# Layer-0 edge weights moved to a PSUM bank of their own and read there by VectorE, with a shorter ring of aggregation banks; layer-2 slot ownership rebalanced

A Trainium2 kernel in raw Bass, reviewed for correctness before it was run.

## The reference

~~~python
import numpy as np
import jax
import jax.numpy as jnp
def _softmax(x, axis=-1):
    return jax.nn.softmax(x, axis=axis)
def _gelu(x):
    return jax.nn.gelu(x, approximate=True)
def _silu(x):
    return jax.nn.silu(x)
def _sigmoid(x):
    return jax.nn.sigmoid(x)
def _layernorm(x, axis=-1, eps=1e-05):
    m = jnp.mean(x, axis=axis, keepdims=True)
    v = jnp.var(x, axis=axis, keepdims=True)
    return (x - m) / jnp.sqrt(v + eps)
def _scatter_add(tgt, idx, src, axis=0):
    return tgt.at[idx].add(src)
def _segment_sum(src, seg, n):
    return jax.ops.segment_sum(src, seg, n)
kernel_name = 'mk_gnn_resnorm_d2_gnn_r32_a4d7d7'
def setup_inputs(seed: int=0):
    np.random.seed(seed)
    _w = jnp.asarray
    def _rec_inputs():
        import jax
        import jax.numpy as jnp
        _gk = jax.random.key(seed)
        x = -0.0003713 + 1 * jax.random.normal(jax.random.fold_in(_gk, 1), (3125, 256), jnp.float32)
        _s = jax.random.randint(jax.random.fold_in(_gk, 2), (25000,), 0, 3125, jnp.int32)
        _d = jax.random.randint(jax.random.fold_in(_gk, 3), (25000,), 0, 3125, jnp.int32)
        _loop = jnp.arange(3125, dtype=jnp.int32)
        src = jnp.concatenate([_s, _d, _loop])
        dst = jnp.concatenate([_d, _s, _loop])
        _o = jnp.argsort(dst, stable=True)
        src = src[_o]
        dst = dst[_o]
        edge_attr_3 = -1.09012e-05 + 0.99985 * jax.random.normal(jax.random.fold_in(_gk, 11), (53125, 3), jnp.float32)
        return (x, src, dst, edge_attr_3)
    x, src, dst, edge_attr_3 = _rec_inputs()
    def _L0_gnn_setup():
        import jax, jax.numpy as jnp
        import numpy as np
        N = 50000
        E = 25000
        F_DIM = 256
        H = 4
        C = 64
        SLOPE = 0.2
        def gat_layer(x, src, dst, W, a_src, a_dst, bias, heads, out_ch):
            n = x.shape[0]
            xW = (x @ W).reshape(n, heads, out_ch)
            alpha_s = jnp.sum(xW * a_src, axis=-1)
            alpha_d = jnp.sum(xW * a_dst, axis=-1)
            e = jax.nn.leaky_relu(alpha_s[src] + alpha_d[dst], SLOPE)
            m = jax.ops.segment_max(e, dst, num_segments=n)
            w = jnp.exp(e - m[dst])
            z = jax.ops.segment_sum(w, dst, num_segments=n)
            alpha = w / z[dst]
            out = jax.ops.segment_sum(xW[src] * alpha[:, :, None], dst, num_segments=n)
            return out.reshape(n, heads * out_ch) + bias
        key = jax.random.key(seed)
        ks = jax.random.split(key, 11)
        s = 0.05
        return {'x': jax.random.normal(ks[0], (N, F_DIM), jnp.float32), 'edge_index': jax.random.randint(ks[1], (2, E), 0, N), 'W1': jax.random.normal(ks[2], (F_DIM, H * C), jnp.float32) * s, 'a_src1': jax.random.normal(ks[3], (H, C), jnp.float32) * s, 'a_dst1': jax.random.normal(ks[4], (H, C), jnp.float32) * s, 'b1': jnp.zeros((H * C,), jnp.float32), 'W2': jax.random.normal(ks[5], (H * C, F_DIM), jnp.float32) * s, 'a_src2': jax.random.normal(ks[6], (1, F_DIM), jnp.float32) * s, 'a_dst2': jax.random.normal(ks[7], (1, F_DIM), jnp.float32) * s, 'b2': jnp.zeros((F_DIM,), jnp.float32)}
    _L0_gnn_all = _L0_gnn_setup()
    _L0_gnn_in = {k: v for k, v in _L0_gnn_all.items() if k in ('W1', 'a_src1', 'a_dst1', 'b1', 'W2', 'a_src2', 'a_dst2', 'b2')}
    del _L0_gnn_all
    def _L1_gnn_setup():
        import jax, jax.numpy as jnp
        import numpy as np
        N = 50000
        E = 12500
        IN = 256
        H = 8
        D = 32
        EF = 3
        key = jax.random.key(seed)
        ks = jax.random.split(key, 8)
        x = jax.random.normal(ks[0], (N, IN), dtype=jnp.float32)
        edge_index = jax.random.randint(ks[1], (2, E), 0, N, dtype=jnp.int64)
        edge_attr = jax.random.normal(ks[2], (E, EF), dtype=jnp.float32)
        W = jax.random.normal(ks[3], (H * D, IN), dtype=jnp.float32) * np.float32(np.sqrt(2.0 / (IN + H * D)))
        a_src = jax.random.normal(ks[4], (H, D), dtype=jnp.float32) * np.float32(np.sqrt(2.0 / (H + D)))
        a_dst = jax.random.normal(ks[5], (H, D), dtype=jnp.float32) * np.float32(np.sqrt(2.0 / (H + D)))
        edge_W = jax.random.normal(ks[6], (H * D, EF), dtype=jnp.float32) * np.float32(np.sqrt(2.0 / (EF + H * D)))
        edge_b = jnp.zeros((H * D,), dtype=jnp.float32)
        bias = jnp.zeros((H * D,), dtype=jnp.float32)
        return {'x': x, 'W': W, 'a_src': a_src, 'a_dst': a_dst, 'edge_W': edge_W, 'edge_b': edge_b, 'bias': bias, 'edge_attr': edge_attr, 'edge_index': edge_index}
    _L1_gnn_all = _L1_gnn_setup()
    _L1_gnn_in = {k: v for k, v in _L1_gnn_all.items() if k in ('W', 'a_src', 'a_dst', 'edge_W', 'edge_b', 'bias')}
    del _L1_gnn_all
    return {'x': x, 'src': src, 'dst': dst, 'edge_attr_3': edge_attr_3, 'L0_gnn_W1': _L0_gnn_in['W1'], 'L0_gnn_a_src1': _L0_gnn_in['a_src1'], 'L0_gnn_a_dst1': _L0_gnn_in['a_dst1'], 'L0_gnn_b1': _L0_gnn_in['b1'], 'L0_gnn_W2': _L0_gnn_in['W2'], 'L0_gnn_a_src2': _L0_gnn_in['a_src2'], 'L0_gnn_a_dst2': _L0_gnn_in['a_dst2'], 'L0_gnn_b2': _L0_gnn_in['b2'], 'L1_gnn_W': _L1_gnn_in['W'], 'L1_gnn_a_src': _L1_gnn_in['a_src'], 'L1_gnn_a_dst': _L1_gnn_in['a_dst'], 'L1_gnn_edge_W': _L1_gnn_in['edge_W'], 'L1_gnn_edge_b': _L1_gnn_in['edge_b'], 'L1_gnn_bias': _L1_gnn_in['bias']}
def reference(x, src, dst, edge_attr_3, L0_gnn_W1, L0_gnn_a_src1, L0_gnn_a_dst1, L0_gnn_b1, L0_gnn_W2, L0_gnn_a_src2, L0_gnn_a_dst2, L0_gnn_b2, L1_gnn_W, L1_gnn_a_src, L1_gnn_a_dst, L1_gnn_edge_W, L1_gnn_edge_b, L1_gnn_bias):
    import jax
    import jax.numpy as jnp
    def _L0_gnn_ref(x, edge_index, W1, a_src1, a_dst1, b1, W2, a_src2, a_dst2, b2):
        import jax, jax.numpy as jnp
        import numpy as np
        N = 50000
        E = 25000
        F_DIM = 256
        H = 4
        C = 64
        SLOPE = 0.2
        def gat_layer(x, src, dst, W, a_src, a_dst, bias, heads, out_ch):
            n = x.shape[0]
            xW = (x @ W).reshape(n, heads, out_ch)
            alpha_s = jnp.sum(xW * a_src, axis=-1)
            alpha_d = jnp.sum(xW * a_dst, axis=-1)
            e = jax.nn.leaky_relu(alpha_s[src] + alpha_d[dst], SLOPE)
            m = jax.ops.segment_max(e, dst, num_segments=n)
            w = jnp.exp(e - m[dst])
            z = jax.ops.segment_sum(w, dst, num_segments=n)
            alpha = w / z[dst]
            out = jax.ops.segment_sum(xW[src] * alpha[:, :, None], dst, num_segments=n)
            return out.reshape(n, heads * out_ch) + bias
        loop = jnp.arange(N)
        src = jnp.concatenate([edge_index[0], loop])
        dst = jnp.concatenate([edge_index[1], loop])
        h = jax.nn.elu(gat_layer(x, src, dst, W1, a_src1, a_dst1, b1, H, C))
        return gat_layer(h, src, dst, W2, a_src2, a_dst2, b2, 1, F_DIM)
    def _L1_gnn_ref(x, W, a_src, a_dst, edge_W, edge_b, bias, edge_attr, edge_index):
        import jax, jax.numpy as jnp
        import numpy as np
        N = 50000
        E = 12500
        IN = 256
        H = 8
        D = 32
        EF = 3
        n = x.shape[0]
        h = (x @ W.T).reshape(n, H, D)
        src, dst = (edge_index[0], edge_index[1])
        h_src = h[src]
        h_dst = h[dst]
        alpha = jnp.einsum('ehd,hd->eh', h_src, a_src) + jnp.einsum('ehd,hd->eh', h_dst, a_dst)
        enc = jax.nn.relu(edge_attr @ edge_W.T + edge_b).reshape(-1, H, D)
        alpha = alpha + jnp.sum(enc * h_dst, axis=-1)
        alpha = jnp.where(alpha >= 0, alpha, 0.2 * alpha)
        amax = jax.ops.segment_max(alpha, dst, num_segments=n)
        ex = jnp.exp(alpha - amax[dst])
        denom = jax.ops.segment_sum(ex, dst, num_segments=n)
        attn = ex / jnp.maximum(denom[dst], 1e-10)
        out = jax.ops.segment_sum(h_src * attn[..., None], dst, num_segments=n)
        return out.reshape(n, H * D) + bias
    edge_index = jnp.stack([src, dst])
    x = _layernorm(x + _L0_gnn_ref(x, edge_index, L0_gnn_W1, L0_gnn_a_src1, L0_gnn_a_dst1, L0_gnn_b1, L0_gnn_W2, L0_gnn_a_src2, L0_gnn_a_dst2, L0_gnn_b2), axis=-1)
    x = _layernorm(x + _L1_gnn_ref(x, L1_gnn_W, L1_gnn_a_src, L1_gnn_a_dst, L1_gnn_edge_W, L1_gnn_edge_b, L1_gnn_bias, edge_attr_3, edge_index), axis=-1)
    return x
_drawn_inputs = setup_inputs
def setup_inputs(seed=0):
    import zlib
    import numpy as np
    out = dict(_drawn_inputs(seed))
    spreads = {'L0_gnn_b1': (0.0, 0.1),
     'L0_gnn_b2': (0.0, 0.1),
     'L1_gnn_edge_b': (0.0, 0.1),
     'L1_gnn_bias': (0.0, 0.1)}
    factors = {'L0_gnn_a_src1': 2.816, 'L0_gnn_a_dst1': 8.0, 'L0_gnn_a_src2': 8.0, 'L0_gnn_a_dst2': 31.93}
    for name, (base, spread) in spreads.items():
        noise = np.random.default_rng([zlib.crc32(name.encode()), seed]).standard_normal(out[name].shape)
        drawn = base * np.exp(spread * noise) if base else spread * noise
        out[name] = jnp.asarray(drawn.astype(out[name].dtype))
    for name, factor in factors.items():
        out[name] = (out[name] * factor).astype(out[name].dtype)
    return out
~~~

## The kernel before

This version passed the check below.

Parts that the change does not touch are left out, as marked.

~~~python
from contextlib import ExitStack
import concourse.bass as bass
from concourse import mybir
F32 = mybir.dt.float32
I32 = mybir.dt.int32
BF16 = mybir.dt.bfloat16
ALU = mybir.AluOpType
ACT = mybir.ActivationFunctionType
AX = mybir.AxisListType
P = 128
N = 3125
D = 256
E = 53125
BLOCKS = -(-N // P)
FULL = N // P
REST = N - FULL * P
TILES = -(-E // P)
SLOTS = TILES + BLOCKS - 1
B = 11
K = SLOTS // B
BPAD = 12
Q = SLOTS // 4
BIG = 1.0e30
FAR = 200000.0
RING = 3
EPS = 1e-5
SLOPE = 0.2
SEED = 4
GATHERS = ((0, 4), (4, 8), (8, B))
FACES = ((0, 2), (2, 4), (4, 6), (6, 8), (8, 10), (10, B))
G = len(FACES)
assert SLOTS == B * K and SLOTS == 4 * Q and Q <= P
HEADS = (4, 1, 8)
CH = tuple(D // h for h in HEADS)
COLS = (CH[0] + 2, CH[1] + 2, CH[2] + 1)
VALS = tuple(h * c for h, c in zip(HEADS, COLS))
ROW = tuple(v + h for v, h in zip(VALS, HEADS))
VMAX, RMAX = max(VALS), max(ROW)
SELF = (True, True, False)
META = tuple(h + 3 for h in HEADS)
EARLY = (1, 1, 4)
HOTS = ((0, 6), (6, B))
OWNER = ("AVAAVAAVAAV", "VAAAAAAAAAA", "VVVAPAPAPAP")
OWN = tuple({e: tuple(s for s in range(B) if o[s] == e) for e in "VAP"} for o in OWNER)
LEAD = (3, 2, 2)
TROW = 8
XPART = 4
PAIRS = (BLOCKS + 1) // 2
READY = (range(0, 8), range(8, 14), range(14, 20), range(20, BLOCKS))
NR = len(READY)
BIASED = 11
LATE = B // 2
FIRST = 3
AHEAD = 11
PEN_F, PEN_B, PEN_L, PEN_R, START = range(5)
AT = (
    dict(tops2=1, links=3, finish=5, mask=6, scores=7, tops=10, hot=4, load=5,
         link=5, exp=7, weights=8, hotT=(3, 4), copy=8,
         endsT=2, cols=4, weightsT=7, hotP=(1, 2), adst=6, scoresT=9),
    dict(tops2=0, links=1, finish=5, mask=6, scores=7, tops=10, hot=3, load=8,
         link=2, exp=7, weights=7, hotT=(0, 1), copy=7,
         endsT=1, cols=4, weightsT=7, hotP=(0, 1), adst=5, scoresT=8),
    dict(links=2, finish=5, mask=10, scores=5, tops=10, hot=7, load=7,
         link=3, exp=6, weights=8, hotT=(2, 6), copy=9,
         endsT=1, cols=4, weightsT=7, hotP=(1, 5), adst=3, scoresT=8),
)
def faces(k):
    if k == 0:
        late = ((6, 0), (7, 1), (8, 2), (9, 3), (10, 4), (10, 5))
        return [(i, 2, i) for i in range(G)] + [(p, 3, i) for p, i in late]
    return [(p, k + 3, i) for i, p in enumerate((0, 2, 4, 6, 8, 9))] if k + 3 < K else []
class Batch:
    def __init__(self, j, u):
        self.j, self.u = (j + u // RING), u % RING
        self.k = self.j * RING + self.u
    def after(self, n):
        return Batch(self.j, self.u + n)
def gat_kernel(nc, x, src, dst, edge_attr, w1, as1, ad1, b1, w2, as2, ad2, b2, w3, as3, ad3, edge_w, edge_b, b3, out):
    ctx = ExitStack()
    with ctx:
        def sb(name, shape, dt=F32):
            return ctx.enter_context(nc.sbuf_tensor(name, shape, dt))
        def dram(name, shape, dt=F32):
            return nc.dram_tensor(name, shape, dt, kind="Internal").ap()
        def sem(name):
            return ctx.enter_context(nc.semaphore(name))
# ... lines 87 to 114 left out
        seg = sb("seg", [8 * B, P])
        expT = sb("expT", [8 * B, 2, P])
        runs = sb("runs", [1, 2, 8 * (B + 1)])
        linkrow = sb("linkrow", [1, 2, 8 * B])
        rise = sb("rise", [1, 8])
        drop = sb("drop", [1, 8])
        scale = sb("scale", [2, 8])
        wgt = sb("wgt", [P, RING, 8 * B])
        prod = sb("prod", [P, 2, 2 * D])
        dots = sb("dots", [P, RING, 8, B])
        wts = [sb(f"wts{l}", [P, 2, D + 2 * HEADS[l]]) for l in range(3)]
        bias = sb("bias", [P, 3, D])
        edgew3 = sb("edgew3", [30, D], BF16)
        ident = sb("ident", [P, P])
        identb = sb("identb", [P, P], BF16)
        pidx = sb("pidx", [P, 1])
# ... lines 131 to 135 left out
        def tile(*shape):
# ... lines 137 to 140 left out
            t = flat[:, at[0] - n:at[0]]
            if len(shape) == 1:
                return t
            return t.rearrange("p (u c) -> p u c", u=shape[0]) if len(shape) == 2 else t.rearrange(
                "p (u c n) -> p u c n", u=shape[0], c=shape[1])
        qz = qzr[:, :].rearrange("p (i b h) -> p i b h", i=3, b=BLOCKS)
# ... lines 147 to 161 left out
        def part(at, n, p=Q):
            return late[0:p, at:at + n]
        flg = part(0, 4 * 5 * P).rearrange("p (c t e) -> p c t e", c=4, t=5)
        attr_g = part(2560, 1536).rearrange("p (c e j) -> p c e j", c=4, j=3)
# ... lines 166 to 176 left out
        avec = [a.rearrange("p (i c) -> p i c", i=2) for a in avec]
        dst_all = sums[:, 0:TILES].bitcast(I32)
        dst_allf = sums[:, TILES:2 * TILES]
        dead = sums[:, 2 * TILES:3 * TILES]
        slot_gt = sums[0:BLOCKS - 1, 1248:1248 + K * BPAD]
        slot_gt2 = sums[0:BLOCKS - 1, 1728:1728 + SLOTS]
        siota = sums[0:BLOCKS - 1, 2168:2168 + K * BPAD]
        siota2 = sums[0:BLOCKS - 1, 2648:2648 + SLOTS]
        counts = sums[:, 3088:3088 + 2 * (BLOCKS - 1)].rearrange("p (i b) -> p i b", i=2)
        bounds = sums[:, 3224:3224 + BLOCKS - 1]
        bound = sums[0:BLOCKS - 1, 3250:3251]
        within = sums[0:BLOCKS - 1, 3251:3252]
        misc = sums[:, 3140:3220]
        lastx, firstx = sums[0:Q, 3188:3193], sums[0:Q, 3196:3201]
        beside = sums[0:Q, 3204:3212].rearrange("p (t c) -> p t c", t=2)
        wide_id = sums[:, 6212:6212 + 3 * P]
        tail_i = sums[0:1, 3300:3300 + 2 * P].bitcast(I32)
        tail_f = sums[0:1, 3600:3600 + 3 * P]
        car1 = sums[0:Q, 5700:6212].rearrange("p (c e) -> p c e", c=4)
        w3in = sums[:, 4000:4000 + 2 * D].rearrange("p (c n) -> p c n", c=2)
        wprod = sums[:, 4600:4600 + 2 * D].rearrange("p (c n) -> p c n", c=2)
        bank = [ctx.enter_context(nc.psum_tensor(f"bank{i}", [P, 512], F32)) for i in range(8)]
        ps_hot, ps_T, ps_e = bank[0], bank[1], bank[2]
        ps_hotb = [[bank[i][:, :].bitcast(BF16) for i in two] for two in ((0, 7), (0, 7), (0, 0))]
        AD, WT, QT, FAC = 0, 264, 352, 440
        ps_left, ps_right = ps_T[0:1, 256:256 + 8 * (B + 1)], ps_T[0:1, 352:352 + 8 * B]
        ps_col = ps_T[0:8 * B, 440:442]
        ps_sum = ([bank[i] for i in (3, 4, 5, 6)], [bank[i] for i in (3, 4, 5, 6)], [bank[i] for i in (3, 4)])
        ps_enc = bank[5]
        ps_hdst = [bank[i] for i in (6, 7)]
        ps_yT = [[bank[i] for i in two] for two in ((3, 4), (0, 7), (0, 7))]
        ps_y = [[bank[i] for i in two] for two in ((5, 6), (1, 2), (1, 2))]
        names = (
            "hot hotp hotT "
            "ad sc1 sc2 sc3 sc "
            "scT scp top0 topf top "
            "endp runl runr "
            "link col seg1 seg "
            "rdrop rrise rscale fac resc "
            "diff exp mask wp w fresh "
            "mulv mula mulp agg add "
            "facep encp enc prod dot "
            "yTp yT yp tval tad biased "
            "h1 h2 h3 "
            "selfq selfz selfr selfm selfx selfa e5 e6 e7 ex e8 "
            "self2 sum stat aggr std rst shf scl norm norm2").split()
        ev = {n: sem("ev_" + n) for n in names}
        s_passed = {}
        s_x = [sem(f"s_x{i}") for i in range(FULL // XPART)]
        s_pad = sem("s_pad")
        s_w = sem("s_w")
        s_late = sem("s_late")
        s_apad = sem("s_apad")
        s_avec = [sem(f"s_avec{l}") for l in range(3)]
        s_dst = sem("s_dst")
        s_got = [sem(f"s_got{i}") for i in range(3)]
        s_flag = sem("s_flag")
# ... lines 234 to 244 left out
        def need(eng, name, count):
            if isinstance(count, int) and count <= 0:
                return
            eng.wait_ge(ev[name], count + SEED)
        def need_apart(eng, *waits):
# ... lines 250 to 259 left out
        def done(inst, name):
            return inst.then_inc(ev[name], 1)
        def in_step(*steps, of=range(-BLOCKS, 2 * BLOCKS)):
            for i in of:
# ... lines 264 to 267 left out
        def table_written(eng, l):
            for u in range(TROW):
                eng.wait_ge(s_tab[l][u], 16 * len(range(u, BLOCKS, TROW)))
        def weighted(eng, l, k, s):
            e = OWNER[l][s]
            before = sum(K * len(OWN[i][e]) for i in range(l))
            need(eng, {"V": "mulv", "A": "mula", "P": "mulp"}[e],
                 before + k * len(OWN[l][e]) + OWN[l][e].index(s) + 1)
        def own(l, b):
            if l == 1:
                return selfs[1][:, b, 0:D].unsqueeze(1)
            return selfs[0][:, b, :].rearrange("p (h c) -> p h c", h=HEADS[0])[:, :, 0:CH[0]]
        def blocks_done(l, blocks):
            return l * K * B + TILES + blocks[-1]
        def ready_after(t, s):
            return [g for g, r in enumerate(READY) if r[-1] + 1 < BLOCKS and t.k * B + s + 1 == TILES + r[-1]]
        def sum_bank(l, t, s):
            return ps_sum[l][(t.k * B + s) % len(ps_sum[l])]
        def links_left(t, H):
            return chain[0:1, t.u, 0:H * (B + 1)]
        def links_right(t, H):
            return chain[0:1, t.u, 8 * (B + 1):8 * (B + 1) + H * B]
        def batches(eng, body):
            for k in range(K):
                body(Batch(k // RING, k % RING), K - k)
        def block_regs(eng, tag):
            return [[eng.alloc_register(f"{tag}{u}_{i}") for i in range(B)] for u in range(RING)]
        MARKS = {}
        block = ctx.enter_context(nc.Block())
        @block.vector
        def _(dve):
            s_passed[dve] = sem("s_passed_dve")
            v = nc.vector
            seeded(dve, "hot sc1 sc2 sc3 sc top0 topf top runl runr fresh rdrop seg1 seg diff mask "
                        "resc mulv add prod dot tad biased h3 selfq selfz selfr e5 e6 e7 e8 sum stat aggr rst shf norm")
            regs = block_regs(dve, "blk_dve")
            step = [0]
            def ch(inst):
                step[0] += 1
                inst.then_inc(p_dve, 1)
                dve.wait_ge(p_dve, step[0])
                return step[0]
            def mark(name):
                MARKS[name] = step[0]
            def ones_cols(l):
                H, V, C = HEADS[l], COLS[l], CH[l]
# ... lines 314 to 317 left out
            def products(l):
                H = HEADS[l]
# ... lines 320 to 339 left out
            off = misc[0:BLOCKS - 1, 1:2].bitcast(I32)
            ch(v.scalar_tensor_tensor(off, ps_e[0:BLOCKS - 1, 0:1], float(TILES), within, ALU.mult, ALU.add))
            shl = misc[0:BLOCKS - 1, 2:3].bitcast(I32)
            pos = misc[0:BLOCKS - 1, 3:4]
# ... lines 344 to 360 left out
            for c in range(2):
                ch(v.tensor_copy(wts[2][:, c, 0:D], bank[0][:, c * D:(c + 1) * D]))
            products(2)
            mark("WA_DONE")
# ... lines 365 to 380 left out
            dve.wait_ge(p_pe, 19)
            ch(v.tensor_copy(index_all[:, :], bank[7][:, 0:SLOTS]))
            mark("INDEX_DONE")
            ch(v.tensor_tensor(flg[:, :, START, 1:], key[:, :, 1:], key[:, :, 0:P - 1], ALU.not_equal))
# ... lines 385 to 505 left out
            for l in range(3):
                H, C, V, VV = HEADS[l], CH[l], COLS[l], VALS[l]
# ... lines 508 to 559 left out
                def scores(t, l=l, H=H, VV=VV):
# ... lines 561 to 569 left out
                    else:
                        need(dve, "w", kk)
                    done(v.tensor_reduce(ad, ps_e[:, AD:AD + 24 * B].rearrange("p (s i n) -> p s n i", s=B, i=3)[:, :, 0:n, :],
                                         AX.X, ALU.add), "sc1")
                    need(dve, "sc1", kk + 1)
                    dve.wait_ge(s_rows[l][t.u], (t.j + 1) * (16 * B))
                    if not SELF[l]:
                        done(v.tensor_tensor(sc, rows[:, t.u, :, VV:VV + H], ad[:, :, 0:H], ALU.add), "sc2")
                        return
                    done(v.tensor_copy(score[:, 1, 0:H * B].rearrange("p (h s) -> p s h", h=H), ad[:, :, H:n]), "sc2")
                    done(v.tensor_tensor(sc, rows[:, t.u, :, VV:VV + H], ad[:, :, 0:H], ALU.add), "sc3")
# ... lines 581 to 584 left out
                def tops(t, l=l, H=H):
                    kk = l * K + t.k
                    R = H * B
# ... lines 588 to 599 left out
                def tops2(t, l=l, H=H):
                    kk = l * K + t.k
                    R = H * B
# ... lines 603 to 622 left out
                def finish_tops(t, l=l, H=H):
                    kk = l * K + t.k
                    R = H * B
# ... lines 626 to 630 left out
                                                seg[0:R, :], ALU.add, ALU.max), "seg")
                    need(dve, "seg", kk + 1)
                    need(dve, "wp", kk)
                    n = 2 if SELF[l] else 1
                    done(v.tensor_tensor(expT[0:R, 0:n, :], scoreT[0:R, 0:n, :],
                                         seg[0:R, :].unsqueeze(1).to_broadcast([R, n, P]), ALU.subtract), "diff")
                def mask(t, l=l, H=H):
                    kk = l * K + t.k
                    R = H * B
                    need(dve, "exp", kk + 1)
                    done(v.tensor_tensor(expT[0:R, 1, :], expT[0:R, 1, :], flags[0:R, t.u, START, :], ALU.mult),
                         "mask")
                def rescale(t, left, l=l, H=H, V=V, VV=VV):
                    kk = l * K + t.k
                    if left > 1:
                        need(dve, "ad", kk + 2)
                    need(dve, "fac", kk + 1)
                    need(dve, "w", kk + 1)
                    need(dve, "add", kk * B)
                    b = dve.snap(regs[t.u][0], min_val=0, max_val=BLOCKS - 1)
                    s = sums[:, bass.ds(b * VV, VV)].rearrange("p (h c) -> p h c", h=H)
                    done(v.tensor_tensor(s, s, ps_e[:, FAC:FAC + H].unsqueeze(2).to_broadcast([P, H, V]), ALU.mult),
                         "resc")
                def mul(t, s, l=l, H=H, V=V):
                    need(dve, "w", l * K + t.k + 1)
                    n = V - 1 if SELF[l] else V
                    r = rows[:, t.u, s, 0:H * V].rearrange("p (h c) -> p h c", h=H)[:, :, 0:n]
                    w = wgt[:, t.u, 0:H * B].rearrange("p (h s) -> p h s", h=H)[:, :, s:s + 1]
                    done(v.tensor_tensor(r, r, w.to_broadcast([P, H, n]), ALU.mult), "mulv")
                def add(t, s, l=l, VV=VV):
                    kk = l * K + t.k
                    b = dve.snap(regs[t.u][s], min_val=0, max_val=BLOCKS - 1)
                    a = sums[:, bass.ds(b * VV, VV)]
                    need(dve, "agg", kk * B + s + 1)
                    if s:
                        need(dve, "add", kk * B + s)
                    else:
                        need(dve, "resc", kk + 1)
                    done(v.tensor_tensor(a, a, sum_bank(l, t, s)[:, 0:VV], ALU.add), "add")
                def dot(t, i):
                    n = t.k * G + i
                    lo, hi = FACES[i]
                    w = (hi - lo) * D
                    need(dve, "enc", n + 1)
                    need(dve, "encp", n + 1)
                    done(v.tensor_tensor(prod[:, i % 2, 0:w], prod[:, i % 2, 0:w], ps_hdst[i % 2][:, 0:w], ALU.mult),
                         "prod")
                def dot2(t, i):
                    n = t.k * G + i
                    lo, hi = FACES[i]
                    need(dve, "prod", n + 1)
                    if i == 0:
                        need(dve, "scT", l * K + t.k - 2)
                    done(v.tensor_reduce(dots[:, t.u, :, lo:hi].rearrange("p h s -> p s h"),
                                         prod[:, i % 2, 0:(hi - lo) * D].rearrange("p (s h c) -> p s h c", h=8, c=CH[2]),
# ... lines 686 to 716 left out
                def period(t, left, l=l):
# ... lines 718 to 722 left out
                    for s in range(B):
                        if l == 2 and left > 2 and s == AT[l]["tops"]:
                            tops(n2)
                        if left > 1:
# ... lines 727 to 732 left out
                            if s == AT[l]["mask"] and SELF[l]:
                                mask(n1)
                        if s + LEAD[l] in OWN[l]["V"]:
                            mul(t, s + LEAD[l])
                        if left > 1 and s + LEAD[l] - B in OWN[l]["V"]:
                            mul(n1, s + LEAD[l] - B)
                        if s == AT[l]["hot"]:
# ... lines 740 to 813 left out
                for s in range(LEAD[l]):
                    if s in OWN[l]["V"]:
                        mul(t0, s)
                if l == 2:
# ... lines 818 to 838 left out
        def _(sp):
# ... lines 840 to 884 left out
            for l in range(3):
                H = HEADS[l]
# ... lines 887 to 956 left out
        def _(pool):
# ... lines 958 to 966 left out
            g.iota(bound, [[0, 1]], base=P - int(FAR), channel_multiplier=P,
                   allow_small_or_imprecise_dtypes=True).then_inc(p_pool, 1)
            g.memset(ident[:, :], 0.0).then_inc(p_pool, 1)
            g.memset(tail_f[:, :], 0.0).then_inc(p_pool, 1)
            g.memset(nodes[:, FULL, :], 0.0).then_inc(p_pool, 1)
# ... lines 972 to 1019 left out
            for l in range(3):
# ... lines 1021 to 1045 left out
                def mul(t, s, l=l):
                    H, V = HEADS[l], COLS[l]
                    n = V - 1 if SELF[l] else V
                    need(pool, "w", l * K + t.k + 1)
                    r = rows[:, t.u, s, 0:H * V].rearrange("p (h c) -> p h c", h=H)[:, :, 0:n]
                    w = wgt[:, t.u, 0:H * B].rearrange("p (h s) -> p h s", h=H)[:, :, s:s + 1]
                    done(g.tensor_tensor(r, r, w.to_broadcast([P, H, n]), ALU.mult), "mulp")
                def self_mul(b, l=l):
                    H = HEADS[l]
# ... lines 1055 to 1057 left out
                def self_add(b, l=l):
                    need(pool, ("selfm", "selfx")[l], b + 1)
                    t = own(l, b)
                    a = sums[:, b * VALS[l]:(b + 1) * VALS[l]].rearrange("p (h c) -> p h c", h=HEADS[l])[:, :, 0:CH[l]]
                    done(g.tensor_tensor(t, t, a, ALU.add), ("selfa", "self2")[l])
                def scale2(b):
                    t = sums[:, b * VALS[2]:(b + 1) * VALS[2]].rearrange("p (h c) -> p h c", h=8)[:, :, 0:CH[2]]
                    done(g.tensor_tensor(t, t, zr[:, b, :].unsqueeze(2).to_broadcast([P, 8, CH[2]]), ALU.mult), "scl")
                def finished(i, l=l):
                    if l == 2:
                        need(pool, "selfr", 2 * NR + i + 1)
                        for b in READY[i]:
                            scale2(b)
                        return
                    need(pool, "selfq", l * NR + i + 1)
                    if i == 0:
# ... lines 1074 to 1083 left out
                def period(t, left, l=l):
                    for s in OWN[l]["P"]:
                        mul(t, s)
                    if left > 3:
# ... lines 1088 to 1097 left out
        def _(act):
# ... lines 1099 to 1112 left out
            def clip(b):
                need(act, "e6", b + 1)
                need(act, "ex", b - 2)
                done(a.activation(work3[:, b % 3, :].rearrange("p (h c) -> p h c", h=HEADS[0]), own(0, b), ACT.Relu,
                                  scale=-1.0), "e7")
            def exponent(b):
# ... lines 1119 to 1121 left out
            def turned(l, b):
                base = l * BLOCKS
                need(act, "yp", base + b - 2)
                need(act, "yTp", base + b + 1)
                done(a.copy(yT[:, b % 3, :, :].rearrange("p c n -> p (c n)"), ps_yT[l][b % 2][:, 0:2 * P]), "yT")
            def store(l, b):
                H, C, V, base = HEADS[l], CH[l], COLS[l], l * BLOCKS
                need(act, "yp", base + b + 1)
                if b >= TROW:
                    act.wait_ge(s_tab[l][b % TROW], 16 * (b // TROW))
                row, y = trow[:, b % TROW, :], ps_y[l][b % 2]
                a.copy(ntab[:, b, 0:2 * H], y[:, D:D + 2 * H])
                if l == 2:
                    need(act, "h1", b - TROW + 1)
                    a.copy(hnode3[:, b, 0, :], y[:, 0:D])
                a.copy(row[:, H * V:H * V + H], y[:, D:D + H])
                done(a.copy(row[:, 0:H * V].rearrange("p (h c) -> p h c", h=H)[:, :, 0:C],
                            y[:, 0:D].rearrange("p (h c) -> p h c", h=H)), "tval")
            def deviation(blocks, first):
# ... lines 1141 to 1143 left out
            def split2(b):
                need(act, "h1", b + 1)
                done(a.copy(hnode3[:, b, 1, :], hdiff[:, b % 3, :]), "h2")
            def rows_on(l, of):
                if l == 1:
                    in_step((clip, 4), (exponent, 3), (lambda b: turned(1, b), 1), (lambda b: store(1, b), 0), of=of)
                    return
                for i in of:
                    in_step((lambda b: b % 2 == 0 and deviation(twos[b // 2], 0), 3), (lambda b: turned(2, b), 1),
# ... lines 1153 to 1156 left out
            for l in range(3):
                H, C, V = HEADS[l], CH[l], COLS[l]
# ... lines 1159 to 1177 left out
                def hotT(t, g, l=l):
# ... lines 1179 to 1181 left out
                    need(act, "agg", (kk - 2) * B)
                    done(a.copy(onehot[:, t.u, lo:hi, :].rearrange("p s e -> p (s e)"),
                                ps_hotb[l][g][:, 0:(hi - lo) * P]), "hotT")
                def scores(t, l=l, H=H):
                    kk = l * K + t.k
                    n = 2 if SELF[l] else 1
                    need(act, "scT", kk + 1)
                    done(a.copy(scoreT[0:H * B, 0:n, :].rearrange("p a e -> p (a e)"),
                                ps_T[0:H * B, 0:n * P]), "scp")
                def link(t, l=l, H=H):
                    kk = l * K + t.k
                    need(act, "runr", kk + 1)
                    need(act, "col", kk)
                    to = [linkrow[0:1, i, 0:H * B].rearrange("p (h s) -> p h s", h=H) for i in range(2)]
                    a.copy(to[0], runs[0:1, 0, 0:H * (B + 1)].rearrange("p (h s) -> p h s", h=H)[:, :, 0:B])
                    done(a.copy(to[1][:, :, 0:B - 1], runs[0:1, 1, 0:H * B].rearrange("p (h s) -> p h s", h=H)[:, :, 1:]),
                         "link")
                def rescale(t, l=l, H=H):
                    kk = l * K + t.k
                    need(act, "rdrop", kk + 1)
                    need(act, "rscale", kk)
                    done(a.activation(rise[0:1, 0:H], drop[0:1, 0:H], ACT.Relu), "rrise")
                    need(act, "rrise", kk + 1)
                    need(act, "fac", kk)
                    done(a.activation(scale[0:1, 0:H], rise[0:1, 0:H], ACT.Exp, scale=-1.0), "rscale")
                def expw(t, l=l, H=H):
                    kk = l * K + t.k
                    n = 2 if SELF[l] else 1
                    need(act, "diff", kk + 1)
                    done(a.activation(expT[0:H * B, 0:n, :], expT[0:H * B, 0:n, :], ACT.Exp), "exp")
                def weights(t, l=l, H=H, V=V):
                    kk = l * K + t.k
                    need(act, "wp", kk + 1)
                    if SELF[l]:
                        a.copy(rows[:, t.u, :, 0:H * V].rearrange("p s (h c) -> p h s c", h=H)[:, :, :, V - 1],
                               ps_e[:, QT:QT + H * B].rearrange("p (h s) -> p h s", h=H))
                    done(a.copy(wgt[:, t.u, 0:H * B], ps_e[:, WT:WT + H * B]), "w")
                def mul(t, s, l=l, H=H, V=V):
                    need(act, "w", l * K + t.k + 1)
                    n = V - 1 if SELF[l] else V
                    for h in range(H):
                        r = rows[:, t.u, s, h * V:h * V + n]
                        i = a.activation(r, r, ACT.Copy, scale=wgt[:, t.u, h * B + s:h * B + s + 1])
                    done(i, "mula")
                def encode(t, i):
                    n = t.k * G + i
                    w = (FACES[i][1] - FACES[i][0]) * D
                    need(act, "facep", n + 1)
                    need(act, "dot", n - 1)
                    done(a.activation(prod[:, i % 2, 0:w], ps_enc[:, 0:w], ACT.Relu), "enc")
                def period(t, left, l=l):
                    n1, n2 = t.after(1), t.after(2)
                    plan = faces(t.k) if l == 2 else []
                    for s in range(B):
                        if left > 1:
                            if s == AT[l]["link"]:
                                link(n1)
                                rescale(n1)
                            if s == AT[l]["exp"]:
                                expw(n1)
                            if s == AT[l]["weights"]:
                                weights(n1)
                        if left > 2 and s == AT[l]["copy"]:
                            scores(n2)
                        for p, k, i in plan:
                            if p == s:
                                encode(Batch(k // RING, k % RING), i)
                        if s + LEAD[l] in OWN[l]["A"]:
                            mul(t, s + LEAD[l])
                        if left > 1 and s + LEAD[l] - B in OWN[l]["A"]:
                            mul(n1, s + LEAD[l] - B)
                        if left > 2 and s in AT[l]["hotT"]:
# ... lines 1254 to 1293 left out
                for s in range(LEAD[l]):
                    if s in OWN[l]["A"]:
                        mul(t0, s)
                if l == 2:
# ... lines 1298 to 1311 left out
        def _(pe):
# ... lines 1313 to 1317 left out
            def boundaries():
                pe.wait_ge(p_dve, MARKS["COUNT_DONE"])
                m.matmul(ps_hot[0:BLOCKS - 1, 0:TILES], counts[:, 0, :], dst_allf, start=True, stop=True).then_inc(p_pe, 1)
                m.matmul(ps_e[0:BLOCKS - 1, 0:1], counts[:, 1, :], ones[:, :], start=True, stop=True).then_inc(p_pe, 1)
            def slot_blocks():
                pe.wait_ge(p_dve, MARKS["GT_DONE"])
# ... lines 1324 to 1327 left out
            def turn_w3():
                pe.wait_ge(p_dve, MARKS["TILE_DONE"])
                pe.wait_ge(s_w, 32)
                for c in range(2):
                    for o in range(2):
                        m.transpose(bank[0][:, c * D + o * P:c * D + (o + 1) * P], w3in[:, o, c * P:(c + 1) * P],
                                    ident[:, :]).then_inc(p_pe, 1)
            def neighbours():
                pe.wait_ge(p_pool, 24)
                pe.wait_ge(p_dve, MARKS["KEY_DONE"])
                for i, (near, far, col) in enumerate(((-1, Q - 1, 0), (1, 1 - Q, 1))):
                    edge = (lastx, firstx)[i]
                    o = ps_e[0:Q, 8 + 4 * i:12 + 4 * i]
                    m.matmul(o, wide_id[0:Q, P + near:P + near + Q], edge[:, 1 - col:5 - col], start=True, stop=False
                             ).then_inc(p_pe, 1)
                    m.matmul(o, wide_id[0:Q, P + far:P + far + Q], edge[:, col:4 + col], start=False, stop=True
                             ).then_inc(p_pe, 1)
            def sources():
                pe.wait_ge(p_dve, MARKS["SRC_DONE"])
                for c in range(4):
                    m.transpose(bank[7][:, c * Q:(c + 1) * Q], srcf[:, c, :], ident[0:Q, 0:Q]).then_inc(p_pe, 1)
            between = {4: turn_w3, 15: neighbours, 16: sources}
            boundaries()
            slot_blocks()
            def turn(l, b):
# ... lines 1353 to 1362 left out
                for c in range(2):
                    i = m.transpose(ps_yT[l][b % 2][:, c * P:(c + 1) * P], y[:, c * P:(c + 1) * P], ident[:, :])
                done(i, "yTp")
            def project(l, b):
# ... lines 1367 to 1370 left out
                for c in range(2):
                    i = m.matmul(ps_y[l][b % 2][:, 0:D + 2 * HEADS[l]], yT[:, b % 3, c, :], wts[l][:, c, :],
                                 start=(c == 0), stop=(c == 1))
                done(i, "yp")
# ... lines 1375 to 1378 left out
            for l in range(3):
                H, C, V, VV = HEADS[l], CH[l], COLS[l], VALS[l]
# ... lines 1381 to 1394 left out
                def adst(t, l=l, H=H):
# ... lines 1396 to 1400 left out
                    for s in range(B):
                        b = pe.snap(regs[t.u][s], min_val=0, max_val=BLOCKS - 1)
                        r = m.matmul(ps_e[:, AD + s * 24:AD + (s + 1) * 24], onehotT[:, t.u, s * P:(s + 1) * P],
                                     dtab3[:, bass.ds(b, 1), :, :].rearrange("p a i n -> p (a i n)"),
                                     start=True, stop=True)
                    done(r, "ad")
                def scoresT(t, l=l, H=H):
                    kk = l * K + t.k
                    if not SELF[l]:
                        need(pe, "diff", kk)
                        need(pe, "dot", (t.k + 1) * G)
                        m.matmul(ps_T[0:H * B, 0:P], dots[:, t.u, :, :].rearrange("p h s -> p (h s)"), ident[:, :],
                                 start=True, stop=False)
                        need(pe, "sc2", kk + 1)
                        done(m.matmul(ps_T[0:H * B, 0:P], score[:, 0, 0:H * B], ident[:, :], start=False, stop=True), "scT")
                        return
                    need_apart(pe, ("sc", kk + 1), ("diff", kk))
                    for i in range(2 if SELF[l] else 1):
                        r = m.transpose(ps_T[0:H * B, i * P:(i + 1) * P], score[:, i, 0:H * B], ident[:, :])
                    done(r, "scT")
                def endsT(t, l=l, H=H):
# ... lines 1422 to 1424 left out
                    need(pe, "top", kk + 1)
                    left = ps_left[:, 0:H * (B + 1)].rearrange("p (h s) -> p h s", h=H)
                    m.matmul(left[:, :, 0], ones[0:1, :], runs[0:1, 0, 0:H * (B + 1)].rearrange(
                        "p (h s) -> p h s", h=H)[:, :, B], start=True, stop=True)
                    m.transpose(left[:, :, 1:], top[0:H * B, 2, P - 1:P],
                                ident[0:H * B, 0:H * B])
                    r = m.transpose(ps_right[:, 0:H * B], top[0:H * B, 2, 0:1], ident[0:H * B, 0:H * B])
                    done(r, "endp")
                def cols(t, l=l, H=H):
                    kk = l * K + t.k
                    need_apart(pe, ("link", kk + 1))
                    for i in range(2):
                        r = m.matmul(ps_col[0:H * B, i:i + 1], linkrow[0:1, i, 0:H * B], ones[0:1, :], start=True, stop=True)
                    done(r, "col")
                def factor(t, l=l, H=H):
                    kk = l * K + t.k
                    need(pe, "rscale", kk + 1)
                    need(pe, "resc", kk)
                    need(pe, "w", kk)
                    need(pe, "sc1", kk + 1)
                    m.matmul(ps_e[:, FAC:FAC + H], carry[:, t.u, :], scale[:, 0:H],
                             start=True, stop=True).then_inc(ev["fac"], 1)
                def weightsT(t, l=l, H=H):
                    kk = l * K + t.k
                    need_apart(pe, ("exp", kk + 1), ("w", kk))
                    if l == 2 and 0 < t.k < K - 1:
                        need(pe, "sc1", kk + 2)
                    m_ = m.transpose(ps_e[:, WT:WT + H * B], expT[0:H * B, 0, :], ident[0:H * B, 0:H * B])
                    if SELF[l]:
                        need_apart(pe, ("mask", kk + 1))
                        m_ = m.transpose(ps_e[:, QT:QT + H * B], expT[0:H * B, 1, :], ident[0:H * B, 0:H * B])
                    done(m_, "wp")
                def sum_slot(t, s, l=l, VV=VV):
                    i = (l * K + t.k) * B + s
                    if s == 0:
                        need(pe, "hotT", 2 * (l * K + t.k) + 2)
                    weighted(pe, l, t.k, s)
                    need(pe, "add", i + 1 - len(ps_sum[l]))
                    done(m.matmul(sum_bank(l, t, s)[:, 0:VV], onehot[:, t.u, s, :], rows[:, t.u, s, 0:VV],
                                  start=True, stop=True), "agg")
                def encode(t, i):
                    n = t.k * G + i
                    if i == 0:
                        pe.wait_ge(s_early[2][t.u], (t.j + 1) * 16 * EARLY[2])
                        need(pe, "hot", 2 * K + t.k + 1)
                    need(pe, "enc", n)
                    lo, hi = FACES[i]
                    for s in range(lo, hi):
                        r = m.matmul(ps_enc[:, (s - lo) * D:(s - lo + 1) * D], attrT[:, t.u, s * P:(s + 1) * P],
                                     edgew3[:, :], start=True, stop=True)
                    done(r, "facep")
                    need(pe, "prod", n - 1)
                    for s in range(lo, hi):
                        b = pe.snap(regs[t.u][s], min_val=0, max_val=BLOCKS - 1)
                        for j in range(3):
# ... lines 1480 to 1564 left out
_INS = ("x", "src", "dst", "edge_attr_3", "L0_gnn_W1", "L0_gnn_a_src1", "L0_gnn_a_dst1", "L0_gnn_b1", "L0_gnn_W2",
        "L0_gnn_a_src2", "L0_gnn_a_dst2", "L0_gnn_b2", "L1_gnn_W", "L1_gnn_a_src", "L1_gnn_a_dst", "L1_gnn_edge_W",
        "L1_gnn_edge_b", "L1_gnn_bias")
def kernel(**inputs):
# ... lines 1569 to 1573 left out
    for name in _INS:
        a = np.ascontiguousarray(inputs[name])
        arrays[f"in_{name}"] = a
        args.append(nc.dram_tensor(f"in_{name}", a.shape, mybir.dt.from_np(a.dtype), kind="ExternalInput").ap())
    out = nc.dram_tensor("out", (N, D), F32, kind="ExternalOutput").ap()
    gat_kernel(nc, *args, out)
    r = run_bass_kernel_spmd(nc, [arrays], core_ids=[0])
    return r.results[0]["out"]
~~~

## The change

In the first GAT layer the transposed edge weights get their own PSUM bank (bank 6), so VectorE's row scaling takes them straight from PSUM instead of from the SBUF copy `wgt`. The bank comes from the layer-0 aggregation ring, which shrinks from four banks to three. TensorE is made to wait for the VectorE multiplies of the previous batch before it overwrites the weights. In the third layer one of the eleven row multiplies per batch moves from VectorE to ScalarE to even out the load.

~~~diff
--- before.py
+++ after.py
@@ -39,9 +39,9 @@
 SELF = (True, True, False)
 META = tuple(h + 3 for h in HEADS)
 EARLY = (1, 1, 4)
 HOTS = ((0, 6), (6, B))
-OWNER = ("AVAAVAAVAAV", "VAAAAAAAAAA", "VVVAPAPAPAP")
+OWNER = ("AVAAVAAVAAV", "VAAAAAAAAAA", "VAVAPAPAPAP")
 OWN = tuple({e: tuple(s for s in range(B) if o[s] == e) for e in "VAP"} for o in OWNER)
 LEAD = (3, 2, 2)
 TROW = 8
 XPART = 4
@@ -200,10 +200,14 @@
         ps_hotb = [[bank[i][:, :].bitcast(BF16) for i in two] for two in ((0, 7), (0, 7), (0, 0))]
         AD, WT, QT, FAC = 0, 264, 352, 440
         ps_left, ps_right = ps_T[0:1, 256:256 + 8 * (B + 1)], ps_T[0:1, 352:352 + 8 * B]
         ps_col = ps_T[0:8 * B, 440:442]
-        ps_sum = ([bank[i] for i in (3, 4, 5, 6)], [bank[i] for i in (3, 4, 5, 6)], [bank[i] for i in (3, 4)])
+        ps_sum = ([bank[i] for i in (3, 4, 5)], [bank[i] for i in (3, 4, 5, 6)], [bank[i] for i in (3, 4)])
         ps_enc = bank[5]
+        def weight_bank(l, t):
+            if l == 0:
+                return bank[6][:, 0:HEADS[0] * B]
+            return ps_e[:, WT:WT + HEADS[l] * B]
         ps_hdst = [bank[i] for i in (6, 7)]
         ps_yT = [[bank[i] for i in two] for two in ((3, 4), (0, 7), (0, 7))]
         ps_y = [[bank[i] for i in two] for two in ((5, 6), (1, 2), (1, 2))]
         names = (
@@ -654,9 +658,10 @@
                 def mul(t, s, l=l, H=H, V=V):
                     need(dve, "w", l * K + t.k + 1)
                     n = V - 1 if SELF[l] else V
                     r = rows[:, t.u, s, 0:H * V].rearrange("p (h c) -> p h c", h=H)[:, :, 0:n]
-                    w = wgt[:, t.u, 0:H * B].rearrange("p (h s) -> p h s", h=H)[:, :, s:s + 1]
+                    w = weight_bank(l, t) if l == 0 else wgt[:, t.u, 0:H * B]
+                    w = w.rearrange("p (h s) -> p h s", h=H)[:, :, s:s + 1]
                     done(v.tensor_tensor(r, r, w.to_broadcast([P, H, n]), ALU.mult), "mulv")
                 def add(t, s, l=l, VV=VV):
                     kk = l * K + t.k
                     b = dve.snap(regs[t.u][s], min_val=0, max_val=BLOCKS - 1)
@@ -1214,9 +1219,9 @@
                     need(act, "wp", kk + 1)
                     if SELF[l]:
                         a.copy(rows[:, t.u, :, 0:H * V].rearrange("p s (h c) -> p h s c", h=H)[:, :, :, V - 1],
                                ps_e[:, QT:QT + H * B].rearrange("p (h s) -> p h s", h=H))
-                    done(a.copy(wgt[:, t.u, 0:H * B], ps_e[:, WT:WT + H * B]), "w")
+                    done(a.copy(wgt[:, t.u, 0:H * B], weight_bank(l, t)), "w")
                 def mul(t, s, l=l, H=H, V=V):
                     need(act, "w", l * K + t.k + 1)
                     n = V - 1 if SELF[l] else V
                     for h in range(H):
@@ -1448,9 +1453,11 @@
                     kk = l * K + t.k
                     need_apart(pe, ("exp", kk + 1), ("w", kk))
                     if l == 2 and 0 < t.k < K - 1:
                         need(pe, "sc1", kk + 2)
-                    m_ = m.transpose(ps_e[:, WT:WT + H * B], expT[0:H * B, 0, :], ident[0:H * B, 0:H * B])
+                    if l == 0:
+                        need(pe, "mulv", t.k * len(OWN[0]["V"]))
+                    m_ = m.transpose(weight_bank(l, t), expT[0:H * B, 0, :], ident[0:H * B, 0:H * B])
                     if SELF[l]:
                         need_apart(pe, ("mask", kk + 1))
                         m_ = m.transpose(ps_e[:, QT:QT + H * B], expT[0:H * B, 1, :], ident[0:H * B, 0:H * B])
                     done(m_, "wp")
~~~

## The check

The check is the build for the chip, then a run in the instruction-level simulator with its race detector on. The run must end, and the outputs must be finite and agree with the reference within bounds. The ways it can end:

A. it passes
B. a data race: two accesses to the same memory (SBUF, PSUM or DRAM) that nothing orders, a PSUM bank conflict among them
C. a semaphore race: a wait that different increments can meet, or an increment or clear that is not ordered with a wait and can change what the wait sees
D. deadlock or hang: instructions wait on each other for ever, whether the build finds the cycle, the simulator stops, or the run times out
E. NaN or inf turns up in an output or on the way
F. wrong values: finite, but they differ from the reference by more than the check allows
G. a read of memory that was never written or still holds another tile's data, or an access out of bounds
H. the build refuses the kernel: no space, an operand or instruction that the hardware rules do not allow, or a check of the builder such as low-precision accumulation
I. the chip stops the program with an error

## The review, before the run

The constants come first. `TILES` is 416, `BLOCKS` 25, `SLOTS` 440, `K` 40 and `B` 11. Layer-0 VectorE owns slots 1, 4, 7 and 10, so `len(OWN[0]["V"])` is 4.

**Bank 6 in layer 0.** TensorE writes it in `weightsT`, ScalarE reads it in `weights`, and VectorE reads it in `mul`.
- Write to ScalarE read: `need(act, "wp", kk + 1)`.
- ScalarE read to VectorE reads: `need(dve, "w", ...+ 1)`. The two readers therefore never overlap on the bank. The Trainium skill's PSUM page counts even two reads of one bank and quadrant as a collision.
- Reads to next write: `need_apart(... ("w", kk))` plus `need(pe, "mulv", t.k * len(OWN[0]["V"]))`. VectorE issues 1, 4, 7, 10 of each batch in order, so 4·k increments are exactly all reads of batches 0..k-1.
- Batch 0 asks for 0 and `need` returns at once. The earlier user is `ps_y[0]` (banks 5, 6). Its reads precede the table, the gather, the scores and `exp`, which `weightsT` awaits.
- The later user is layer-1 slot 3, behind layer-1 VectorE multiplies that follow every layer-0 read.

**Deadlock from the new wait.** This place deserves the least trust. TensorE at slot 7 runs `weightsT(n1)` and needs `mul(t, 10)`, which VectorE issues at its slot 7 (`s + LEAD[l]` = 10).
- VectorE first needs `mask(n1)` at slot 6, which hangs on ScalarE's `exp`, and adds through slot 6, which TensorE has already produced.
- `scores` can wait for `w` of n1, which depends on this same `weightsT`. That is a cycle only if `scores` precedes the multiply within slot 7. The shown order is mask, then both `mul` calls, then `hot`. The six omitted lines under `left > 1` fit `tops2`, `links` and `finish`; `scores(n2)` belongs under `left > 2`. No cycle appears.

**Three aggregation banks.** TensorE and VectorE both use `sum_bank`, and the wait is `i + 1 - len(ps_sum[l])`. Slot i thus waits for the add of i-3, the last user of its bank.
- Layer crossing: slot 438 used bank 3 (438 % 3 = 0), and layer-1 slot 440 uses bank 3 again while its `add` wait covers only slots through 436. However, layer-1 slot 0 belongs to VectorE (`"VAAAA..."`). `weighted` waits for a `mulv` that VectorE issues after all layer-0 adds. Slot 441 and bank 4 follow in TensorE order. This is safe.
- Progress: sum slot 3 now needs `add(t, 0)`, hence `resc` and `fac` of t. Layer 2 already needs that by slot 2 with its two banks in the same shared code, so `factor` is issued early enough. With VectorE stopped at slot d, TensorE still reaches slot d+2. The layer-0 VectorE needs (`endsT` 2 for `links` 3, `cols` 4 for `finish` 5, `adst` 6 for `scores` 7, `scoresT` 9 for `tops` 10) lie within that.

**Layer-2 ownership.** `"VAVAPAPAPAP"` has eleven letters. Every count in `weighted` derives from `OWN`.
- ScalarE now does slot 1 in the prologue (`range(LEAD[l])`) and at s = 10 for n1 (10+2-11 = 1), after `weights(n1)` at s = 8. The order 1, 3, 5, 7, 9 matches the index in `OWN`.
- VectorE order is 0, then 2.
- TensorE slot 1 of n1 now waits for the end of ScalarE's period t. The work there (`scores(n2)` at 9, `encode` at 8 and 9, or 10 for k = 0) needs TensorE's period t, not slot 1 of n1.
- The ready group at batch 38, s = 10 comes after the `add` in VectorE's code.

**Checked and safe.**
- Operand rules: the VectorE multiply has one PSUM input, and both inputs start at partition 0. The `[P,4,1]` broadcast resembles the one in `rescale`.
- Unwritten reads: the transpose fills all 128 partitions of columns 0..43.
- Column V-1, written by `weights`, stays outside `n = V - 1`.
- `QT`, `AD` and `FAC` stay in `ps_e` with unchanged waits; layers 1 and 2 keep the old weight location.
- Numerics: the weights have the same fp32 values, read from PSUM instead of from their copy.

Chances: A 0.88, B 0.04, C 0.01, D 0.04, E 0.005, F 0.01, G 0.005, H 0.01, I 0.
Forecast: A

## The result

The version passed the check. It also gave the right result on a Trainium2 chip.

## An earlier try

An earlier version of this change failed with a data race:

~~~text
PsumBankConflict: PSUM bank conflict (core 0): DVE READ(bank6) and the earlier Activation READ(bank6) both use PSUM bank 6, partitions 0-31, and nothing orders them: the earlier instruction is Activation instruction #125 and engine DVE is only synchronized with Activation instructions through #123. Two engines may not access one 2048-byte PSUM bank within the same 32-partition quadrant at the same time, reads included and whether or not their bytes overlap (here partitions 0-127 on Activation and 0-127 on DVE): the bank is one single-ported RAM per partition and the hardware does not arbitrate. On trn2 the NEFF runs to completion and NRT reports TRAINIUM_NC_ERROR_TYPE_PSUM_COLLISION (NRT_EXEC_COMPLETED_WITH_ERR, code 1004), a colliding read can return corrupted data and a colliding Activation or DVE write is mostly dropped; measured for every pairing of a PE write, an Activation read or write and a DVE read or write in one block, clean across quadrants and across banks. Order the two with a semaphore wait, or put them on different banks. (neuron-cc's scheduler fences such pairs, in a pass concourse does not run; Tile serializes the accesses to each PSUM bank.)
[cut]
~~~

From that version to this one:

~~~diff
--- before.py
+++ after.py
@@ -199,19 +199,19 @@
         ps_hot, ps_T, ps_e = bank[0], bank[1], bank[2]
         ps_hotb = [[bank[i][:, :].bitcast(BF16) for i in two] for two in ((0, 7), (0, 7), (0, 0))]
         AD, WT, QT, FAC = 0, 264, 352, 440
         ps_left, ps_right = ps_T[0:1, 256:256 + 8 * (B + 1)], ps_T[0:1, 352:352 + 8 * B]
         ps_col = ps_T[0:8 * B, 440:442]
         ps_sum = ([bank[i] for i in (3, 4, 5)], [bank[i] for i in (3, 4, 5, 6)], [bank[i] for i in (3, 4)])
         ps_enc = bank[5]
         def weight_bank(l, t):
             if l == 0:
-                return bank[6][:, t.k % 2 * HEADS[0] * B:(t.k % 2 + 1) * HEADS[0] * B]
+                return bank[6][:, 0:HEADS[0] * B]
             return ps_e[:, WT:WT + HEADS[l] * B]
         ps_hdst = [bank[i] for i in (6, 7)]
         ps_yT = [[bank[i] for i in two] for two in ((3, 4), (0, 7), (0, 7))]
         ps_y = [[bank[i] for i in two] for two in ((5, 6), (1, 2), (1, 2))]
         names = (
             "hot hotp hotT "
             "ad sc1 sc2 sc3 sc "
             "scT scp top0 topf top "
             "endp runl runr "
@@ -650,19 +650,19 @@
                         need(dve, "ad", kk + 2)
                     need(dve, "fac", kk + 1)
                     need(dve, "w", kk + 1)
                     need(dve, "add", kk * B)
                     b = dve.snap(regs[t.u][0], min_val=0, max_val=BLOCKS - 1)
                     s = sums[:, bass.ds(b * VV, VV)].rearrange("p (h c) -> p h c", h=H)
                     done(v.tensor_tensor(s, s, ps_e[:, FAC:FAC + H].unsqueeze(2).to_broadcast([P, H, V]), ALU.mult),
                          "resc")
                 def mul(t, s, l=l, H=H, V=V):
-                    need(dve, "wp" if l == 0 else "w", l * K + t.k + 1)
+                    need(dve, "w", l * K + t.k + 1)
                     n = V - 1 if SELF[l] else V
                     r = rows[:, t.u, s, 0:H * V].rearrange("p (h c) -> p h c", h=H)[:, :, 0:n]
                     w = weight_bank(l, t) if l == 0 else wgt[:, t.u, 0:H * B]
                     w = w.rearrange("p (h s) -> p h s", h=H)[:, :, s:s + 1]
                     done(v.tensor_tensor(r, r, w.to_broadcast([P, H, n]), ALU.mult), "mulv")
                 def add(t, s, l=l, VV=VV):
                     kk = l * K + t.k
                     b = dve.snap(regs[t.u][s], min_val=0, max_val=BLOCKS - 1)
                     a = sums[:, bass.ds(b * VV, VV)]
@@ -1449,19 +1449,19 @@
                     need(pe, "sc1", kk + 1)
                     m.matmul(ps_e[:, FAC:FAC + H], carry[:, t.u, :], scale[:, 0:H],
                              start=True, stop=True).then_inc(ev["fac"], 1)
                 def weightsT(t, l=l, H=H):
                     kk = l * K + t.k
                     need_apart(pe, ("exp", kk + 1), ("w", kk))
                     if l == 2 and 0 < t.k < K - 1:
                         need(pe, "sc1", kk + 2)
                     if l == 0:
-                        need(pe, "mulv", (t.k - 1) * len(OWN[0]["V"]))
+                        need(pe, "mulv", t.k * len(OWN[0]["V"]))
                     m_ = m.transpose(weight_bank(l, t), expT[0:H * B, 0, :], ident[0:H * B, 0:H * B])
                     if SELF[l]:
                         need_apart(pe, ("mask", kk + 1))
                         m_ = m.transpose(ps_e[:, QT:QT + H * B], expT[0:H * B, 1, :], ident[0:H * B, 0:H * B])
                     done(m_, "wp")
                 def sum_slot(t, s, l=l, VV=VV):
                     i = (l * K + t.k) * B + s
                     if s == 0:
                         need(pe, "hotT", 2 * (l * K + t.k) + 2)
~~~

## Which parts matter

Each of these was run through the same check:

- the change without its part at lines 43 to 43 (from `OWNER = ("AVAAVAAVAAV", "VAAAAAAAAAA", "VVVAPAPAPAP")`) of the kernel before: passed the check
- the change without its part at lines 658 to 658 (from `w = wgt[:, t.u, 0:H * B].rearrange("p (h s) -> p h s", h=H)[:, :, s:s `) of the kernel before: passed the check

## Why

The riskiest place is bank 6 in layer 0, which TensorE writes and both ScalarE and VectorE read. Several waits carry it; those between VectorE and the other two engines are the ones that had to be got right.

**Same batch, ScalarE read before VectorE reads.** `weights` copies `weight_bank(l, t)` into `wgt` and raises `w`. VectorE's `mul` then waits with `need(dve, "w", l * K + t.k + 1)`.

In the earlier try this wait was `"wp" if l == 0 else "w"`. `wp` is raised by TensorE, and ScalarE's copy waits for it too, so both readers were released together. That try failed with "DVE READ(bank6) and the earlier Activation READ(bank6)". Two reads are enough: the Trainium skill's page on PSUM counts any two engines on one bank and quadrant at the same time as a collision, reads included.

**VectorE reads before the next write.** `weightsT` now has `need(pe, "mulv", t.k * len(OWN[0]["V"]))`. VectorE owns slots 1, 4, 7 and 10. With `LEAD[0]` equal to 3 it issues them in that order, so 4·k increments mean that every read of batches 0 to k-1 is over. The last batch, k = 39, asks for 156 of 160.

The old waits `exp` and `w` would not cover this. `w` of the previous batch precedes its multiplies, and `exp` of the next batch does not depend on the multiply of slot 10.

**VectorE reads before ScalarE's next read.** The same `mulv` wait closes this pair. ScalarE reads batch k+1 only after its `wp`, which TensorE raises after all multiplies of batch k.

The earlier try asked for `(t.k - 1) * len(OWN[0]["V"])` and alternated two column ranges of the same bank. Separate columns do not separate accesses within a bank. With only the `w` wait mended, the multiply of slot 10 of one batch would still have been unordered with TensorE's write, and ScalarE's read, for the next. That combination was not run, nor was the present version without its `mulv` wait.

**End of layer 0.** Layer 1 takes bank 6 at its slot 3, where i = 443 and `need(pe, "add", i + 1 - len(ps_sum[l]))` asks for 440 adds. The last of these follows an `agg` that waited for the multiply of slot 10. All layer-0 reads of bank 6 are therefore over.

**Ring of three.** Within layer 0 the wait covers slot i-3, the previous user of the bank. At the crossing it falls short: layer 1 restarts the index although 440 is not a multiple of 3, and its own wait, with a length of four, looks one slot further back than layer 0's ring allows. Layer-1 slots 0 and 1 use banks 3 and 4, last used by slots 438 and 439, while their `add` waits ask for 437 and 438 only.

`weighted` is enough to close it. `OWNER[1][0]` is V, so TensorE waits for `mulv` 161, VectorE's first layer-1 multiply, which comes after all layer-0 adds in VectorE's code.

**Progress.** In code order VectorE has `mask(n1)` at step 6 and the multiply of slot 10 at step 7. TensorE's `weightsT(n1)`, marked 7 in `AT`, waits for that multiply. The multiply itself needs only `w` of the current batch, and `mask(n1)` needs `exp`, which comes before `weightsT(n1)`. No cycle arises.

**Parts left out.** With `OWNER` as before the check still passed, so the rebalancing is not needed for the pass. With VectorE reading `wgt` as before it also passed, so that read from PSUM is not needed either.

In the earlier try both a multiply against its own batch's copy and a multiply against the next batch's copy were open. If #125 counts ScalarE's instructions from the start, the message is about the first pair. `turned` and `store` take four copies for each of 25 blocks, and the 28 scalings of batch 0 (seven slots, four heads) come before batch 1's copy, so #125 can only be batch 0's copy. Three lines were changed together, and none of them was run alone.

## On a chip

The race detector let every pair on bank 6 pass as ordered, so by that account they should not meet on hardware either, where, by the Trainium skill's page on PSUM, the chip does not arbitrate and a colliding read can return wrong data. The version gave the right result on a Trainium2 chip, but nothing shown says how many runs that was or whether it was faster.

## The review in hindsight

The forecast was right. The deciding step was to list all three users of bank 6 and give each pair a wait: `need(dve, "w", ...)` for the copy before the multiplies, and `need(pe, "mulv", t.k * len(OWN[0]["V"]))` for the multiplies before the next write. The review also said that reads against reads collide, which is the fault the earlier try hit.

One step is thinner than it looks. "The two readers therefore never overlap on the bank" is drawn from the `w` wait alone, which orders only a batch's copy before its own multiplies. The multiply of slot 10 against the next batch's copy needs the `mulv` wait and the `wp` behind it. The review quotes that wait in its next point but never joins it to this pair.

It found that the ring wait is too weak at the layer crossing (438 against 436), and closed it with the owner of layer-1 slot 0.

For bank 6's later user it argued through the layer-1 multiplies. The `add` wait at slot 443 asks for exactly 440 and is the shorter proof.

## What to carry to other kernels

When a second engine starts to read a PSUM bank directly, order every pair of engines on that bank, the two readers included: a signal from the producer releases both readers at once. Separate columns of one bank are no double buffer between engines, so the next write must wait until all reads of the previous data have been counted. When the length of a ring changes, recount wherever the next phase restarts the index or waits with another length: for each of its first uses, find the last user of that bank and check what orders the two.
